# Scratch buffers shared with the Strassen operands, a longer ring of combined quarters, and a mix of seven-product and whole blocks in the late rows

A Trainium2 kernel in raw Bass, reviewed for correctness before it was run.

## The reference

~~~python
import numpy as np
import jax
import jax.numpy as jnp
def _softmax(x, axis=-1):
    return jax.nn.softmax(x, axis=axis)
def _gelu(x):
    return jax.nn.gelu(x, approximate=True)
def _silu(x):
    return jax.nn.silu(x)
def _sigmoid(x):
    return jax.nn.sigmoid(x)
def _layernorm(x, axis=-1, eps=1e-05):
    m = jnp.mean(x, axis=axis, keepdims=True)
    v = jnp.var(x, axis=axis, keepdims=True)
    return (x - m) / jnp.sqrt(v + eps)
def _scatter_add(tgt, idx, src, axis=0):
    return tgt.at[idx].add(src)
def _segment_sum(src, seg, n):
    return jax.ops.segment_sum(src, seg, n)
kernel_name = 'mk_adj_preln_d2_adj_r2_2010b6'
def setup_inputs(seed: int=0):
    np.random.seed(seed)
    _w = jnp.asarray
    def _rec_inputs():
        import jax
        import jax.numpy as jnp
        _gk = jax.random.key(seed)
        x = -0.000929 + 1 * jax.random.normal(jax.random.fold_in(_gk, 1), (8192, 64), jnp.float32)
        _a = jax.random.bernoulli(jax.random.fold_in(_gk, 2), 0.000244141, (8192, 8192))
        _a = jnp.logical_or(_a, jnp.swapaxes(_a, -1, -2))
        _a = jnp.logical_or(_a, jnp.eye(8192, dtype=bool))
        _af = _a.astype(jnp.float32)
        _af = _af * jax.random.uniform(jax.random.fold_in(_gk, 3), (8192, 8192), jnp.float32, 0.05, 1)
        adj = _af
        return (x, adj)
    x, adj = _rec_inputs()
    def _L0_gnn_setup():
        import jax, jax.numpy as jnp
        import numpy as np
        P_DROP = 0.1
        key = jax.random.key(seed)
        k1, k2, k3 = jax.random.split(key, 3)
        N, D = (8192, 64)
        x = jax.random.normal(k1, (N, D), dtype=jnp.float32)
        adj = jax.random.uniform(k2, (N, N), dtype=jnp.float32)
        u = jax.random.uniform(k3, (N, D), dtype=jnp.float32)
        return {'x': x, 'adj': adj, 'u': u}
    _L0_gnn_all = _L0_gnn_setup()
    _L0_gnn_in = {k: v for k, v in _L0_gnn_all.items() if k in ('u',)}
    del _L0_gnn_all
    def _L1_gnn_setup():
        import jax, jax.numpy as jnp
        import numpy as np
        N = 8192
        F_IN = 64
        F_OUT = 64
        key = jax.random.key(seed)
        k1, k2, k3 = jax.random.split(key, 3)
        inp = jax.random.normal(k1, (N, F_IN), dtype=jnp.float32)
        adj = jax.random.uniform(k2, (N, N), dtype=jnp.float32)
        limit = np.sqrt(6.0 / (F_IN + F_OUT)).astype(np.float32)
        W = jax.random.uniform(k3, (F_IN, F_OUT), dtype=jnp.float32, minval=-limit, maxval=limit)
        b = jnp.zeros((F_OUT,), dtype=jnp.float32)
        return {'input': inp, 'adj': adj, 'W': W, 'b': b}
    _L1_gnn_all = _L1_gnn_setup()
    _L1_gnn_in = {k: v for k, v in _L1_gnn_all.items() if k in ('W', 'b')}
    del _L1_gnn_all
    return {'x': x, 'adj': adj, 'L0_gnn_u': _L0_gnn_in['u'], 'L1_gnn_W': _L1_gnn_in['W'], 'L1_gnn_b': _L1_gnn_in['b']}
def reference(x, adj, L0_gnn_u, L1_gnn_W, L1_gnn_b):
    import jax
    import jax.numpy as jnp
    def _L0_gnn_ref(x, adj, u):
        import jax, jax.numpy as jnp
        import numpy as np
        P_DROP = 0.1
        keep = (u >= P_DROP).astype(x.dtype)
        x_drop = x * keep / (1.0 - P_DROP)
        return jnp.matmul(adj, x_drop)
    def _L1_gnn_ref(input, adj, W, b):
        import jax, jax.numpy as jnp
        import numpy as np
        N = 8192
        F_IN = 64
        F_OUT = 64
        h = input @ W
        out = adj @ h + b
        return out
    h = jnp.maximum(_layernorm(x, axis=-1), 0.0)
    x = x + _L0_gnn_ref(h, adj, L0_gnn_u)
    h = jnp.maximum(_layernorm(x, axis=-1), 0.0)
    x = x + _L1_gnn_ref(h, adj, L1_gnn_W, L1_gnn_b)
    return x
_drawn_inputs = setup_inputs
def setup_inputs(seed=0):
    import zlib
    import numpy as np
    out = dict(_drawn_inputs(seed))
    spreads = {'L1_gnn_b': (0.0, 0.1)}
    factors = {}
    for name, (base, spread) in spreads.items():
        noise = np.random.default_rng([zlib.crc32(name.encode()), seed]).standard_normal(out[name].shape)
        drawn = base * np.exp(spread * noise) if base else spread * noise
        out[name] = jnp.asarray(drawn.astype(out[name].dtype))
    for name, factor in factors.items():
        out[name] = (out[name] * factor).astype(out[name].dtype)
    return out
~~~

## The kernel before

This version passed the check below.

Parts that the change does not touch are left out, as marked.

~~~python
import concourse.bass as bass
from concourse import mybir
from contextlib import ExitStack
P = 128
N = 8192
D = 64
BLK = 512
BLOCKS = N // BLK
TILES = BLK // P
HALVES = 2
HALF_BLK = BLK // HALVES
HALF_TILES = TILES // HALVES
UNITS = BLOCKS + 1
PAIRS = BLOCKS // 2
KEPT = 2
SLOTS = 16
AHEAD_ROWS, AHEAD_TO = 2, BLOCKS
SEVEN_FROM = 4
SEVEN_LOAD, SEVEN_MADE, SEVEN_SETS, QUARTERS = 2, 3, 2, 4
SUM_BANKS, SEVEN_BANKS = 4, 2
STEP, BLOCK_LOAD, LANDING, MARGIN, H2_LEAD, SEVEN_OFF, LATE_OFF = 0.858, 2.49, 1.6, 8.0, 8.0, (12.0, 8.0), (14.0, 30.0)
PARTS = [(0, PAIRS // 2), (PAIRS // 2, PAIRS)]
PART_OF = [n for n, (p0, p1) in enumerate(PARTS) for _ in range(p0, p1)]
A11_B11, S2_T2, S1_T1, S4_B22, S3_T3 = (0, 0, 0), (0, 0, 1), (1, 0, 0), (0, 1, 0), (0, 1, 1)
BOTH_NODES = 2
TERMS = [(1, BOTH_NODES, A11_B11, True), (1, 1, S2_T2, True), (1, 1, S3_T3, True),
         (2, BOTH_NODES, A11_B11, True), (2, BOTH_NODES, S1_T1, True), (2, BOTH_NODES, S2_T2, True),
         (2, BOTH_NODES, S4_B22, False)]
SQ = 32
DROP = 0.1
EPS = 1e-05
class Load:
    def __init__(self, kind, i, k):
        self.kind, self.i, self.k = kind, i, k
        self.size = 0.5 if kind == "top" and i == 0 else 1.0
        self.first = self.until = None
    def offset(self, i):
        return i % 2 * HALF_TILES * BLK if self.kind == "top" and self.i else 0
class Item:
    def __init__(self, kind, operands, k, row=None, unit=None, tiles=range(TILES)):
        self.kind, self.operands, self.k, self.row, self.unit, self.tiles = kind, operands, k, row, unit, tiles
        self.steps = 2 if kind == "one" else 3.5 if kind == "seven" else len(tiles)
        self.needs = k + 2 if tiles.stop == TILES or k else 1
        self.sum = None
    def loads(self):
# ... lines 46 to 51 left out
def merged(queues, windows):
    total = sum(t.steps * STEP for q in queues for t in q)
    done, now, out = [0] * len(queues), 0.0, []
    while any(d < len(q) for d, q in zip(done, queues)):
        best = None
        for n, q in enumerate(queues):
            if done[n] == len(q):
                continue
            begin, end = windows[n][0], max(total - windows[n][1], windows[n][0] + 1.0)
            if now < begin and any(d < len(r) and now >= w[0] for d, r, w in zip(done, queues, windows)):
                continue
            at = begin + (end - begin) * (done[n] + 0.5) / len(q)
            if best is None or at < best[0]:
                best = (at, n)
        t = queues[best[1]][done[best[1]]]
        done[best[1]] += 1
        out.append(t)
        now += t.steps * STEP
    return out
class Order:
    def __init__(self):
        self.whole = {}
        self.left = [[Load("left", half, pair) for pair in range(PAIRS)] for half in range(HALVES)]
        self.top = [[Load("top", p, half) for p in range(PAIRS)] for half in range(HALVES)]
        self.waiting = []
    def operand(self, i, k):
        if i == 0:
            return i, [self.left[half][k // 2] for half in range(HALVES)]
        return i, [self.whole.setdefault((i, k), Load("whole", i, k))]
    def one(self, s, k):
        return Item("one", [self.operand(s, k)], k, s, s + 1)
    def both(self, s, k):
        whole = s < SEVEN_FROM or (s, k) == (BLOCKS - 1, BLOCKS - 2)
        return Item("both" if whole else "seven", [self.operand(s, k)], k, s, s + 1)
    def layer_1_of(self, s):
        far = [j for j in range(s, BLOCKS) if not stays(s, j)]
        near = [j for j in range(s, BLOCKS) if stays(s, j)]
        return [self.one(s, j) for j in far + near[::-1]]
    def layer_1_of_half(self, half):
        near = [pair for pair in range(PAIRS) if stays(0, 2 * pair)]
        far = [pair for pair in range(PAIRS) if not stays(0, 2 * pair)]
        return [Item("one", [(0, [self.left[half][pair]])], 2 * pair, 0, half)
                for pair in (near + far if half == 0 else far + near[::-1])]
    def layer_2_of(self, k, ones):
        late = []
        if k % 2 == 0:
            other = ones.pop(0)
            late.append(Item("mix", [self.operand(k, k), other.operands[0]], k, k + 1, k + 2))
            late[-1].k1 = other.k
        if 0 < k < BLOCKS - 1:
            late.append(self.both(k + 1, k))
        for p in range(PAIRS - 1, -1, -1):
            if 2 * p + 1 <= k:
                if stays(2 * p, k):
                    late.append(Item("pair", [self.operand(2 * p, k), self.operand(2 * p + 1, k)], k))
                else:
                    again = [(i, [Load("again", i, k)]) for i in (2 * p, 2 * p + 1)]
                    self.waiting.append((min(k + 2, BLOCKS), Item("pair", again, k)))
        return late
    def first_rows(self):
        items, kept, more, ready, here = [], [], [], [], set()
        array = transfer = 0.0
        self.taken = set()
        for unit in range(AHEAD_ROWS + HALVES):
            s = unit - 1
            if unit < HALVES:
                own = self.layer_1_of_half(unit)
            else:
                ones = self.layer_1_of(s)
# ... lines 121 to 123 left out
                own += ones
            if 1 <= unit <= HALVES:
                half = unit - 1
                for i in range(1, BLOCKS):
                    tiles = range(half * HALF_TILES, (half + 1) * HALF_TILES)
                    more.append(Item("ahead", [(i, [self.top[half][i // 2]])], 0, i, None, tiles))
                    self.taken.add((i, 0))
            if unit > HALVES:
                for i in range(s + 1, AHEAD_TO):
                    more.append(Item("ahead", [self.operand(i, s - 1)], s - 1, i))
            while own or any(t.unit == unit for t in kept + more):
                kept_now = [t for t in kept if t.needs <= len(ready) and ready[t.needs - 1] <= array]
                more_now = [t for t in more if ready[t.needs - 1] <= array]
                if kept_now and (array < transfer + BLOCK_LOAD + LANDING or not (own or more_now)):
                    t = kept_now[0]
                elif more_now and (not own or array < transfer + BLOCK_LOAD + LANDING + MARGIN):
                    t = more_now[0]
                elif own:
# ... lines 142 to 150 left out
                for load in t.loads():
                    if load not in here:
                        here.add(load)
                        transfer += BLOCK_LOAD * load.size
                        array = max(array, transfer + LANDING)
                array += t.steps * STEP
                items.append(t)
            ready.append(array + H2_LEAD)
        for t in [t for t in more if t.k == 0 and t.kind == "ahead"]:
            items.append(t)
            more.remove(t)
        return items, kept + [t for t in more if t.kind != "ahead"]
    def items(self):
        items, left = self.first_rows()
        for s in range(AHEAD_ROWS + 1, BLOCKS + 1):
            ones = self.layer_1_of(s)
            both = left + [self.both(s, j) for j in range(s - 1) if s < BLOCKS and (s, j) not in self.taken]
            left = []
            late = self.layer_2_of(s - 1, ones)
            again = [t for at, t in self.waiting if at <= s]
            if s == BLOCKS:
                items += [t for t in again if t.k < s - 1] + late + [t for t in again if t.k == s - 1]
            else:
                work = STEP * sum(t.steps for t in ones + both + late)
                loads = BLOCK_LOAD * (len(ones) + len(both) + 1)
                again = again[:max(0, int((0.97 * work - loads) / (2 * BLOCK_LOAD - 4 * STEP * 0.97)))]
                items += merged([both, ones, again, late], [SEVEN_OFF, (0, 0), (0, 0), LATE_OFF])
            self.waiting = [w for w in self.waiting if w[1] not in again]
        assert not self.waiting
        return items
def plan():
    items = Order().items()
    loads = []
    for n, t in enumerate(items):
        t.n = n
        for load in t.loads():
            if load.first is None:
                load.first = n
                loads.append(load)
            load.until = n
    sevens = [t for t in items if t.kind == "seven"]
    loads.sort(key=lambda load: load.first - (SEVEN_LOAD if items[load.first].kind == "seven" else 0))
    free, holder, count = [-1] * SLOTS, [None] * SLOTS, [0] * SLOTS
    for n, load in enumerate(loads):
        load.slot = min(range(SLOTS), key=lambda q: free[q])
        assert free[load.slot] < min(later.first for later in loads[n:]), "a block needs a slot that is still held"
        count[load.slot] += 1
        load.before, load.arrived = holder[load.slot], 16 * count[load.slot]
        holder[load.slot], free[load.slot] = load, load.until
    released = -1
    for load in loads:
        released = max(released, load.before.until if load.before else -1)
        load.released = released
    for n, t in enumerate(sevens):
        t.nth, t.set = n, n % SEVEN_SETS
        t.at = max(t.n - SEVEN_MADE, t.loads()[0].released, sevens[n - SEVEN_SETS].n if n >= SEVEN_SETS else 0)
        t.at_others = max(t.at, sevens[n - 1].n if n else 0)
        assert t.at_others < t.n
    unit_items = {m: [[], []] for m in range(UNITS)}
    for n, t in enumerate(items):
        if t.unit is not None:
            for half in range(2):
                if t.kind in ("one", "seven") or (t.kind == "both" and half != t.row % 2) \
                        or (t.kind == "mix" and half == 1):
                    unit_items[t.unit][half].append(n)
    unit_first = {m: {half: h[0] for half, h in enumerate(halves) if h} for m, halves in unit_items.items()}
    unit_last = {m: {half: h[-1] for half, h in enumerate(halves) if h} for m, halves in unit_items.items()}
    unit_end = {max(t.n for t in items if t.unit == m): m for m in range(UNITS)}
    sums, row_sum = [], {}
    for n, t in enumerate(items):
        if t.kind == "pair":
            t.sum = Sum(t.operands[0][0] // 2, None, n)
            sums.append(t.sum)
        elif t.kind == "mix":
            t.sum = Sum(t.k // 2, 0, n)
            sums.append(t.sum)
        elif t.kind == "ahead":
            t.sum = Sum(t.row // 2, t.row % 2, n)
            t.sum.ahead = t.row
            sums.append(t.sum)
        elif t.kind in ("both", "seven"):
            if (t.row, t.kind) not in row_sum:
                row_sum[t.row, t.kind] = Sum(t.row // 2, t.row % 2, n)
                row_sum[t.row, t.kind].seven = t.row if t.kind == "seven" else None
                sums.append(row_sum[t.row, t.kind])
            t.sum = row_sum[t.row, t.kind]
        if t.sum is not None:
            t.sum.last = n
    done, ahead_done, opened, seven_done = 0, {}, set(), {}
    for q in sorted(sums, key=lambda q: q.last):
        q.earlier = done
        halves = {(q.p, half) for half in ((0, 1) if q.half is None else (q.half,))}
        assert not halves & opened or halves <= opened
        q.opens = not halves & opened
        opened |= halves
        done += len(TERMS) if q.seven is not None else 1 if q.ahead is None else 2
        q.done = done
        if q.seven is not None:
            assert not q.opens
            seven_done[q.seven] = done
        if q.ahead is not None:
# ... lines 252 to 254 left out
    for q in sums:
        if q.seven is not None:
            q.before = q_before or max((r for r in bank_of[SUM_BANKS:] if r), key=lambda r: r.done)
            q_before = q
            continue
        q.bank = min(range(SUM_BANKS if q.last >= sevens[0].n else len(bank_free)), key=lambda b: bank_free[b])
        assert bank_free[q.bank] < q.first, "more open sums than banks"
        q.before = bank_of[q.bank]
        bank_free[q.bank], bank_of[q.bank] = q.last, q
    pair_end = {}
    for q in sums:
        pair_end[q.p] = max(pair_end.get(q.p, -1), q.last)
    finals = sorted(range(PAIRS), key=lambda p: pair_end[p])
    return items, loads, sums, sevens, ahead_done, seven_done, unit_first, unit_last, unit_end, pair_end, finals
def bass_gnn(nc, x, adj, u, wb, out):
    f32 = mybir.dt.float32
    ALU, ACT, AX = mybir.AluOpType, mybir.ActivationFunctionType, mybir.AxisListType
    (items, loads, sums, sevens, ahead_done, seven_done, unit_first, unit_last, unit_end, pair_end,
     finals) = plan()
    closing = {q.last: q for q in sums}
    final_of = {p: n for n, p in enumerate(finals)}
    final_end = {pair_end[p]: p for p in finals}
    END = len(items)
    assert sorted(ahead_done) == list(range(1, BLOCKS))
    last = items[-1]
    assert last.kind == "pair" and last.sum.first == last.sum.last == END - 1 and finals[-1] == last.sum.p
    def last_bank(part):
        return (last.sum.bank + part) % SUM_BANKS
    def nodes_of(part):
        return slice(part * BLK // 2, (part + 1) * BLK // 2)
    def row_of(m):
        return max(0, m - 1)
    def tile_of(k, j):
        return (k // 2 * TILES + j) * 2 + k % 2
    def unit_tiles(m):
        tiles = width(m) // P
        at = tile_of(row_of(m), m * HALF_TILES if m < HALVES else 0)
        return slice(at, at + 2 * tiles - 1, 2)
    def width(m):
        return HALF_BLK if m < HALVES else BLK
    with ExitStack() as ctx:
        def sb(name, shape, dt=f32):
            return ctx.enter_context(nc.sbuf_tensor(name, shape, dt))
        def sem(name):
            return ctx.enter_context(nc.semaphore(name))
        blocks = sb("blocks", [P, SLOTS, TILES * BLK])
        features = sb("features", [P, N // P, 2 * D])
        x1 = sb("x1", [P, PAIRS, BLK])
        acc = sb("acc", [P, PAIRS, BLK])
        centring = sb("centring", [P, 2 * D])
        w_twice = sb("w_twice", [P, D + 1])
        bias = w_twice[:, D:D + 1]
        eps = sb("eps", [P, 2])
        quarters = sb("quarters", [P, QUARTERS, TILES // 2, HALF_BLK])
        mixed = sb("mixed", [P, SEVEN_SETS, 4, TILES // 2, D])
        square = sb("square", [P, N // P])
        dev = sb("dev", [P, N // P])
        total2 = sb("total2", [P, TILES])
        square2 = sb("square2", [P, TILES])
        dev2 = sb("dev2", [P, TILES])
        turned = sb("turned", [P, TILES, D])
        u_sb = acc[:, :, :].rearrange("p a (t d) -> p (a t) d", d=D)
        row_sums = ctx.enter_context(nc.psum_tensor("row_sums", [P, 2, BLK], f32))
        banks = ctx.enter_context(nc.psum_tensor("banks", [P, SUM_BANKS + SEVEN_BANKS, BLK], f32))
        centred = [banks[:, n, :] for n in range(SUM_BANKS + SEVEN_BANKS)] + [row_sums[:, 1, :]]
        centred = [bank.rearrange("p (t d) -> p t d", d=D) for bank in centred]
        block_arrived = [sem(f"block_arrived{n}") for n in range(SLOTS)]
        x_arrived = [sem(f"x_arrived{n}") for n in range(len(PARTS))]
        u_arrived = [sem(f"u_arrived{n}") for n in range(len(PARTS))]
        weights_arrived = sem("weights_arrived")
        cleared = sem("cleared")
        centring_made = sem("centring_made")
        warm = sem("warm")
        x_centred = sem("x_centred")
        x_squared = sem("x_squared")
        x_summed = sem("x_summed")
        x_dev = sem("x_dev")
        x_scale = sem("x_scale")
        keep_scaled = sem("keep_scaled")
        xd_ready = sem("xd_ready")
        used = sem("used")
        row_summed = sem("row_summed")
        row_turned = sem("row_turned")
        row_placed = sem("row_placed")
        row_placed_act = sem("row_placed_act")
        seven_made = sem("seven_made")
        seven_mixed = sem("seven_mixed")
        last_summed = sem("last_summed")
# ... lines 343 to 353 left out
        def final_banks(n):
            return row_sums if n % 2 else banks[:, SUM_BANKS:SUM_BANKS + 2, :]
        def quarter(t, nodes, tiles):
            tile_rows = blocks[:, t.loads()[0].slot, :].rearrange("p (t n) -> p t n", n=BLK)
            return tile_rows[:, tiles * 2:tiles * 2 + 2, nodes * HALF_BLK:(nodes + 1) * HALF_BLK]
        def combined(t, n):
            return quarters[:, (3 * t.nth + n) % QUARTERS, :, :]
        def features_of(t, tiles, layer):
            at = tile_of(t.k, 2 * tiles)
# ... lines 363 to 373 left out
        def _(sp):
# ... lines 375 to 378 left out
            for load in loads:
# ... lines 380 to 384 left out
                elif load.kind == "top" and i == 0:
                    at = HALF_TILES * BLK
                    to, of = blocks[:, slot, 0:at], adj[BLOCKS, :, k * at:(k + 1) * at]
                elif load.kind == "top":
                    to, of = blocks[:, slot, :], adj[(2 * i + k) * BLOCKS, :, :]
                elif i == 0:
                    to = blocks[:, slot, :].rearrange("p (h c) -> p h c", h=HALVES)
                    of = adj[0:BLOCKS].rearrange("(h a) p (b c) -> a b p h c", h=HALVES, b=2)[k // 2, k % 2]
                else:
                    to, of = blocks[:, slot, :], adj[i * BLOCKS + k, :, :]
                sp.dma_start(to, of).then_inc(block_arrived[slot], 16)
            for n, p in enumerate(finals[:-1]):
# ... lines 397 to 405 left out
        def _(pool):
# ... lines 407 to 409 left out
            pool.dma_start(w_twice[D:P, :], wb).then_inc(weights_arrived, 16)
            nc.gpsimd.memset(centring[:, :], 0.0).then_inc(centring_made, 1)
            pool.wait_ge(centring_made, 1)
            for n in range(2):
                half = centring[(1 - n) * D:(2 - n) * D, n * D:(n + 1) * D]
                nc.gpsimd.memset(half, -1.0 / D).then_inc(centring_made, 1)
            for n in range(2):
                pool.wait_ge(centring_made, 3 + n)
                nc.gpsimd.affine_select(out=centring[:, :], in_=centring[:, :], compare_op=ALU.not_equal,
                                        fill=1.0 - 1.0 / D, base=(2 * n - 1) * D, pattern=[[-1, 2 * D]],
                                        channel_multiplier=1).then_inc(centring_made, 1)
        @block.scalar
        def _(act):
# ... lines 423 to 426 left out
            def deviation_x(p):
                t = pair_tiles(p)
                act.wait_ge(x_summed, p + 1)
                nc.scalar.activation(dev[:, t], square[:, t], ACT.Sqrt, bias=eps[:, 1:2],
                                     scale=(1.0 - DROP) ** 2 / D).then_inc(x_dev, 1)
            act.wait_ge(cleared, 2)
            nc.scalar.activation(dev[:, 0:1], eps[:, 0:1], ACT.Sqrt).then_inc(warm, 1)
            act.wait_ge(warm, 1)
            for p in range(PAIRS):
                squares_x(p)
                deviation_x(p)
            for m in range(UNITS):
# ... lines 439 to 445 left out
                for a in range(P // SQ):
                    nc.scalar.activation(turned[a * SQ:(a + 1) * SQ, 0:tiles, SQ:D], part[:, :, a, :], ACT.Copy)\
                        .then_inc(row_placed_act, 1)
                if m == 0:
# ... lines 450 to 455 left out
        def _(dve):
            def sum_squares_x(p):
                t = pair_tiles(p)
                dve.wait_ge(x_squared, p + 1)
                nc.vector.tensor_reduce(square[:, t], features[:, t, D:2 * D], AX.X, ALU.add).then_inc(x_summed, 1)
            def scale_x(p):
                t = pair_tiles(p)
                dve.wait_ge(x_dev, p + 1)
                nc.vector.reciprocal(square[:, t], dev[:, t]).then_inc(x_scale, 1)
                dve.wait_ge(x_scale, p + 1)
                dve.wait_ge(u_arrived[PART_OF[p]], 16)
                nc.vector.scalar_tensor_tensor(
                    out=u_sb[:, t, :], in0=u_sb[:, t, :], scalar=DROP,
                    in1=square[:, t].unsqueeze(2).to_broadcast([P, 2 * TILES, D]), op0=ALU.is_ge, op1=ALU.mult)\
                    .then_inc(keep_scaled, 1)
            def drop_x(p):
                dve.wait_ge(keep_scaled, p + 1)
                nc.vector.scalar_tensor_tensor(
                    out=features[:, pair_tiles(p), 0:D], in0=x_centred_of(p), scalar=0.0,
                    in1=u_sb[:, pair_tiles(p), :], op0=ALU.max, op1=ALU.mult).then_inc(xd_ready, 1)
            h2_steps, row_steps = [0], [0]
            def link2(instruction):
# ... lines 478 to 480 left out
            def unit_of_layer_1(m):
                s, tiles = row_of(m), width(m) // P
                shape = [P, tiles, D]
                mine, sums_of_row = turned[:, 0:tiles, :], x1_of(m)
                mean, var, std = total2[:, 0:tiles], square2[:, 0:tiles], dev2[:, 0:tiles]
                power = row_sums[:, m % 2, 0:tiles * D].rearrange("p (t d) -> p t d", d=D)
                dve.wait_ge(used, max(unit_last[m].values()) + 1)
                if s:
                    dve.wait_ge(sum_added, max(ahead_done[s], seven_done.get(s, 0)))
                for half in unit_last[m]:
                    row_steps[0] += 1
# ... lines 492 to 501 left out
                for a in range(P // SQ):
                    nc.vector.tensor_copy(turned[a * SQ:(a + 1) * SQ, 0:tiles, 0:SQ], part[:, :, a, :])\
                        .then_inc(row_placed, 1)
                dve.wait_ge(row_placed, (m + 1) * (P // SQ))
# ... lines 506 to 509 left out
                link2(nc.vector.tensor_tensor(power, mine, mine, ALU.mult))
                nc.vector.tensor_reduce(var, power, AX.X, ALU.add).then_inc(h2_summed, 1)
                dve.wait_ge(h2_dev, m + 1)
                link2(nc.vector.reciprocal(var, std))
                nc.vector.scalar_tensor_tensor(
                    out=features[:, unit_tiles(m), D:2 * D], in0=mine, scalar=0.0,
                    in1=var.unsqueeze(2).to_broadcast(shape), op0=ALU.max, op1=ALU.mult)\
                    .then_inc(h2_ready, 1)
            def make_quarters(t):
                a11, a12, a21, a22 = (quarter(t, nodes, tiles) for nodes in range(2) for tiles in range(2))
                b11, b12, b21, b22 = (features_of(t, tiles, layer) for tiles in range(2) for layer in (1, 2))
                t1, t2, t3, t4 = (mixed[:, t.set, n, :, :] for n in range(4))
                dve.wait_ge(h2_ready, t.needs)
                if t.nth >= SEVEN_SETS:
                    dve.wait_ge(used, sevens[t.nth - SEVEN_SETS].n + 1)
                nc.vector.tensor_tensor(t1, b12, b11, ALU.subtract).then_inc(seven_mixed, 1)
                nc.vector.tensor_tensor(t3, b22, b12, ALU.subtract).then_inc(seven_mixed, 1)
                dve.wait_ge(seven_mixed, 4 * t.nth + 1)
                nc.vector.tensor_tensor(t2, b22, t1, ALU.subtract).then_inc(seven_mixed, 1)
                dve.wait_ge(seven_mixed, 4 * t.nth + 3)
                nc.vector.tensor_tensor(t4, b21, t2, ALU.subtract).then_inc(seven_mixed, 1)
                dve.wait_ge(block_arrived[t.loads()[0].slot], t.loads()[0].arrived)
                nc.vector.tensor_tensor(combined(t, 0), a21, a22, ALU.add).then_inc(seven_made, 1)
                nc.vector.tensor_tensor(a21, a11, a21, ALU.subtract).then_inc(seven_made, 1)
            def make_other_quarters(t):
                a11, a12 = (quarter(t, 0, tiles) for tiles in range(2))
                s1, s2, s4 = (combined(t, n) for n in range(3))
                if t.nth:
                    dve.wait_ge(used, sevens[t.nth - 1].n + 1)
                dve.wait_ge(seven_made, 4 * t.nth + 1)
                nc.vector.tensor_tensor(s2, s1, a11, ALU.subtract).then_inc(seven_made, 1)
                dve.wait_ge(seven_made, 4 * t.nth + 3)
                nc.vector.tensor_tensor(s4, a12, s2, ALU.subtract).then_inc(seven_made, 1)
            def add_seven(q):
                dve.wait_ge(used, q.last + 1)
                for n, (layer, nodes, (bank, half, column), shared) in enumerate(TERMS):
                    if n == 0:
                        dve.wait_ge(sum_added, q.earlier)
                    elif TERMS[n - 1][0] == layer:
                        dve.wait_ge(sum_added, q.earlier + n)
                    at = q.half if layer == 2 else 1 - q.half
                    to = (acc if layer == 2 else x1)[at * D:(at + 1) * D, q.p, :]
                    found = banks[half * D:(half + 1) * D, SUM_BANKS + bank, :]
                    if nodes != BOTH_NODES:
                        to, found = to[:, nodes_of(nodes)], found[:, nodes_of(column)]
                    elif shared:
                        to = to.rearrange("p (h c) -> p h c", h=2)
                        found = found[:, nodes_of(column)].unsqueeze(1).to_broadcast([D, 2, HALF_BLK])
                    nc.vector.tensor_tensor(to, to, found, ALU.add).then_inc(sum_added, 1)
            def add_sum(q):
                at = slice(0, P) if q.half is None else slice(q.half * D, (q.half + 1) * D)
                dve.wait_ge(used, q.last + 1)
                if q.earlier:
                    dve.wait_ge(sum_added, q.earlier)
                else:
                    dve.wait_ge(xd_ready, PAIRS)
                mine = acc[at, q.p, :]
# ... lines 567 to 585 left out
                    .then_inc(finished_taken, 1)
            for p in range(PAIRS + 1):
                if p < PAIRS:
                    sum_squares_x(p)
                if p:
                    scale_x(p - 1)
                    drop_x(p - 1)
            def add_last(part):
                dve.wait_ge(last_summed, part + 1)
                dve.wait_ge(sum_added, last.sum.earlier + part)
                mine = acc[:, last.sum.p, nodes_of(part)]
                nc.vector.tensor_tensor(mine, mine, banks[:, last_bank(part), nodes_of(part)], ALU.add)\
                    .then_inc(sum_added, 1)
            def last_pair_of_rows(part):
                mine = x1[:, last.sum.p, nodes_of(part)]
                dve.wait_ge(finished_ready, PAIRS + part)
                nc.vector.tensor_tensor(mine, mine, final_banks(PAIRS - 1 + part)[:, 0, 0:BLK // 2], ALU.add)\
                    .then_inc(finished_taken, 1)
            for n in range(END - 1):
                if n in closing:
                    (add_sum if closing[n].seven is None else add_seven)(closing[n])
                for t in sevens:
                    if t.at == n:
                        make_quarters(t)
                    if t.at_others == n:
                        make_other_quarters(t)
                if n - 1 in unit_end:
                    unit_of_layer_1(unit_end[n - 1])
                if n - 1 in final_end:
                    pair_of_rows(final_end[n - 1])
            add_last(0)
            if END - 2 in final_end:
                pair_of_rows(final_end[END - 2])
            add_last(1)
            last_pair_of_rows(0)
            last_pair_of_rows(1)
        @block.tensor
        def _(pe):
            def arrived(t):
                for load in t.loads():
                    if load.first == t.n:
                        pe.wait_ge(block_arrived[load.slot], load.arrived)
            def pieces(operand, k, j):
                i, loads = operand
                if i:
                    at = loads[0].offset(i) + (j % HALF_TILES if loads[0].kind == "top" else j) * BLK
                    return [(slice(0, BLK), blocks[:, loads[0].slot, at:at + BLK])]
                found = []
                for half in range(HALVES):
                    at = ((half if loads[0].kind == "again" else k % 2) * TILES + j) * HALF_BLK
# ... lines 636 to 639 left out
            def layer_1(t, operand, k, j, half, last):
                at = slice(half * D, (half + 1) * D)
                (nodes, tile), = pieces(operand, k, j)
                start, started[t.unit, half] = not started[t.unit, half], True
                return nc.tensor.matmul(row_sums[at, t.unit % 2, nodes], features[:, tile_of(k, j), 0:D], tile,
                                        start=start, stop=last and t.n == unit_last[t.unit][half],
                                        skip_group_check=t.row >= SEVEN_FROM)
            def layer_1_of_half_row(t):
                load = t.operands[0][1][0]
                for j in range(2 * TILES):
                    half, at = j % 2, j * HALF_BLK
                    done = nc.tensor.matmul(row_sums[half * D:(half + 1) * D, t.unit % 2, 0:HALF_BLK],
                                            features[:, tile_of(t.k + j // TILES, j % TILES), 0:D],
                                            blocks[:, load.slot, at:at + HALF_BLK],
                                            start=j < 2 and t.n == unit_first[t.unit][half],
                                            stop=j >= 2 * TILES - 2 and t.n == unit_last[t.unit][half])
                return done
            def layer_1_ahead(t, j, half):
# ... lines 658 to 673 left out
            def seven(t):
                a11, a12, s3, a22 = (quarter(t, nodes, tiles) for nodes in range(2) for tiles in range(2))
                s1, s2, s4 = (combined(t, n) for n in range(3))
                b11, b12, b21, b22 = (features_of(t, tiles, layer) for tiles in range(2) for layer in (1, 2))
                t1, t2, t3, t4 = (mixed[:, t.set, n, :, :] for n in range(4))
                opens, closes = t.n == t.sum.first, t.n == t.sum.last
                def product(to, of, by, j, first=False):
# ... lines 681 to 684 left out
                def of_layer_1(half, nodes, of, by, j):
                    nc.tensor.matmul(row_sums[half * D:(half + 1) * D, t.unit % 2, nodes_of(nodes)], by[:, j, :],
                                     of[:, j, :], start=not started[t.unit, half], stop=t.n == unit_last[t.unit][half],
                                     skip_group_check=True)
                    started[t.unit, half] = True
                pe.wait_ge(seven_mixed, 4 * t.nth + 4)
                for j in range(2):
                    product(A11_B11, a11, b11, j, first=True)
                    of_layer_1(1, 1, a22, t4, j)
                for j in range(2):
                    of_layer_1(j, 0, a12, b21, j)
                pe.wait_ge(seven_made, 4 * t.nth + 2)
                for j in range(2):
                    product(S1_T1, s1, t1, j, first=True)
                    product(S3_T3, s3, t3, j, first=True)
                pe.wait_ge(seven_made, 4 * t.nth + 4)
                for j in range(2):
                    product(S2_T2, s2, t2, j)
                    done = product(S4_B22, s4, b22, j)
                return done
            def lower(t, j):
# ... lines 706 to 709 left out
            def multiply(t):
                s, m = t.row, t.unit
                if m is not None and m >= 2 and t.n == min(unit_first[m].values()):
                    pe.wait_ge(h2_ready, m - 1)
# ... lines 714 to 744 left out
            def finish_pair(p):
                n = final_of[p]
                if n == 0:
                    pe.wait_ge(weights_arrived, 32)
                    pe.wait_ge(sum_added, max(seven_done.values()))
                if n >= 2:
                    pe.wait_ge(rows_ready, 2 * (n - 1))
# ... lines 752 to 802 left out
def kernel(x, adj, L0_gnn_u, L1_gnn_W, L1_gnn_b):
# ... lines 804 to 820 left out
    args = [nc.dram_tensor(f"in_{name}", a.shape, mybir.dt.from_np(a.dtype), kind="ExternalInput").ap()
            for name, a in arrays.items()]
    out = nc.dram_tensor("out", (P, PAIRS, BLK), mybir.dt.float32, kind="ExternalOutput").ap()
# ... lines 824 to 828 left out
~~~

## The change

The change makes the second combined quarter, S2, early, together with S1 and S3, so that only S4 still waits for the previous seven-product block. The ring of quarters grows from four to five for this, and the space comes from placing `turned`, `centring`, `square` and `dev` inside `mixed`. From row 11 on, some blocks go back to plain whole products, spread evenly over the row, to balance VectorE against TensorE. A plan-time assertion states the condition under which the shared space is safe.

~~~diff
--- before.py
+++ after.py
@@ -15,9 +15,9 @@
 KEPT = 2
 SLOTS = 16
 AHEAD_ROWS, AHEAD_TO = 2, BLOCKS
 SEVEN_FROM = 4
-SEVEN_LOAD, SEVEN_MADE, SEVEN_SETS, QUARTERS = 2, 3, 2, 4
+SEVEN_LOAD, SEVEN_MADE, SEVEN_SETS, QUARTERS, SEVENS = 2, 3, 2, 5, 10
 SUM_BANKS, SEVEN_BANKS = 4, 2
 STEP, BLOCK_LOAD, LANDING, MARGIN, H2_LEAD, SEVEN_OFF, LATE_OFF = 0.858, 2.49, 1.6, 8.0, 8.0, (12.0, 8.0), (14.0, 30.0)
 PARTS = [(0, PAIRS // 2), (PAIRS // 2, PAIRS)]
 PART_OF = [n for n, (p0, p1) in enumerate(PARTS) for _ in range(p0, p1)]
@@ -80,9 +80,10 @@
         return i, [self.whole.setdefault((i, k), Load("whole", i, k))]
     def one(self, s, k):
         return Item("one", [self.operand(s, k)], k, s, s + 1)
     def both(self, s, k):
-        whole = s < SEVEN_FROM or (s, k) == (BLOCKS - 1, BLOCKS - 2)
+        spread = k * max(0, s - SEVENS) // s != (k + 1) * max(0, s - SEVENS) // s
+        whole = s < SEVEN_FROM or spread or (s, k) == (BLOCKS - 1, BLOCKS - 2)
         return Item("both" if whole else "seven", [self.operand(s, k)], k, s, s + 1)
     def layer_1_of(self, s):
         far = [j for j in range(s, BLOCKS) if not stays(s, j)]
         near = [j for j in range(s, BLOCKS) if stays(s, j)]
@@ -203,10 +204,10 @@
         load.released = released
     for n, t in enumerate(sevens):
         t.nth, t.set = n, n % SEVEN_SETS
         t.at = max(t.n - SEVEN_MADE, t.loads()[0].released, sevens[n - SEVEN_SETS].n if n >= SEVEN_SETS else 0)
-        t.at_others = max(t.at, sevens[n - 1].n if n else 0)
-        assert t.at_others < t.n
+        t.at_last = max(t.at, sevens[n - 1].n if n else 0)
+        assert t.at_last < t.n
     unit_items = {m: [[], []] for m in range(UNITS)}
     for n, t in enumerate(items):
         if t.unit is not None:
             for half in range(2):
@@ -215,8 +216,9 @@
                     unit_items[t.unit][half].append(n)
     unit_first = {m: {half: h[0] for half, h in enumerate(halves) if h} for m, halves in unit_items.items()}
     unit_last = {m: {half: h[-1] for half, h in enumerate(halves) if h} for m, halves in unit_items.items()}
     unit_end = {max(t.n for t in items if t.unit == m): m for m in range(UNITS)}
+    assert all(t.at >= max(n for n, m in unit_end.items() if m < t.unit) + 2 for t in sevens)
     sums, row_sum = [], {}
     for n, t in enumerate(items):
         if t.kind == "pair":
             t.sum = Sum(t.operands[0][0] // 2, None, n)
@@ -300,20 +302,19 @@
         blocks = sb("blocks", [P, SLOTS, TILES * BLK])
         features = sb("features", [P, N // P, 2 * D])
         x1 = sb("x1", [P, PAIRS, BLK])
         acc = sb("acc", [P, PAIRS, BLK])
-        centring = sb("centring", [P, 2 * D])
         w_twice = sb("w_twice", [P, D + 1])
         bias = w_twice[:, D:D + 1]
         eps = sb("eps", [P, 2])
         quarters = sb("quarters", [P, QUARTERS, TILES // 2, HALF_BLK])
         mixed = sb("mixed", [P, SEVEN_SETS, 4, TILES // 2, D])
-        square = sb("square", [P, N // P])
-        dev = sb("dev", [P, N // P])
         total2 = sb("total2", [P, TILES])
         square2 = sb("square2", [P, TILES])
         dev2 = sb("dev2", [P, TILES])
-        turned = sb("turned", [P, TILES, D])
+        turned = mixed[:, 0, 0:2, :, :].rearrange("p n t d -> p (n t) d")
+        centring = mixed[:, 1, 0, :, :].rearrange("p t d -> p (t d)")
+        square, dev = mixed[:, 1, 1, 0, :], mixed[:, 1, 1, 1, :]
         u_sb = acc[:, :, :].rearrange("p a (t d) -> p (a t) d", d=D)
         row_sums = ctx.enter_context(nc.psum_tensor("row_sums", [P, 2, BLK], f32))
         banks = ctx.enter_context(nc.psum_tensor("banks", [P, SUM_BANKS + SEVEN_BANKS, BLK], f32))
         centred = [banks[:, n, :] for n in range(SUM_BANKS + SEVEN_BANKS)] + [row_sums[:, 1, :]]
@@ -530,17 +531,16 @@
                 nc.vector.tensor_tensor(t4, b21, t2, ALU.subtract).then_inc(seven_mixed, 1)
                 dve.wait_ge(block_arrived[t.loads()[0].slot], t.loads()[0].arrived)
                 nc.vector.tensor_tensor(combined(t, 0), a21, a22, ALU.add).then_inc(seven_made, 1)
                 nc.vector.tensor_tensor(a21, a11, a21, ALU.subtract).then_inc(seven_made, 1)
-            def make_other_quarters(t):
-                a11, a12 = (quarter(t, 0, tiles) for tiles in range(2))
-                s1, s2, s4 = (combined(t, n) for n in range(3))
+                dve.wait_ge(seven_made, 4 * t.nth + 1)
+                nc.vector.tensor_tensor(combined(t, 1), combined(t, 0), a11, ALU.subtract).then_inc(seven_made, 1)
+            def make_last_quarter(t):
                 if t.nth:
                     dve.wait_ge(used, sevens[t.nth - 1].n + 1)
-                dve.wait_ge(seven_made, 4 * t.nth + 1)
-                nc.vector.tensor_tensor(s2, s1, a11, ALU.subtract).then_inc(seven_made, 1)
                 dve.wait_ge(seven_made, 4 * t.nth + 3)
-                nc.vector.tensor_tensor(s4, a12, s2, ALU.subtract).then_inc(seven_made, 1)
+                nc.vector.tensor_tensor(combined(t, 2), quarter(t, 0, 1), combined(t, 1), ALU.subtract)\
+                    .then_inc(seven_made, 1)
             def add_seven(q):
                 dve.wait_ge(used, q.last + 1)
                 for n, (layer, nodes, (bank, half, column), shared) in enumerate(TERMS):
                     if n == 0:
@@ -606,10 +606,10 @@
                     (add_sum if closing[n].seven is None else add_seven)(closing[n])
                 for t in sevens:
                     if t.at == n:
                         make_quarters(t)
-                    if t.at_others == n:
-                        make_other_quarters(t)
+                    if t.at_last == n:
+                        make_last_quarter(t)
                 if n - 1 in unit_end:
                     unit_of_layer_1(unit_end[n - 1])
                 if n - 1 in final_end:
                     pair_of_rows(final_end[n - 1])
~~~

## The check

The check is the build for the chip, then a run in the instruction-level simulator with its race detector on. The run must end, and the outputs must be finite and agree with the reference within bounds. The ways it can end:

A. it passes
B. a data race: two accesses to the same memory (SBUF, PSUM or DRAM) that nothing orders, a PSUM bank conflict among them
C. a semaphore race: a wait that different increments can meet, or an increment or clear that is not ordered with a wait and can change what the wait sees
D. deadlock or hang: instructions wait on each other for ever, whether the build finds the cycle, the simulator stops, or the run times out
E. NaN or inf turns up in an output or on the way
F. wrong values: finite, but they differ from the reference by more than the check allows
G. a read of memory that was never written or still holds another tile's data, or an access out of bounds
H. the build refuses the kernel: no space, an operand or instruction that the hardware rules do not allow, or a check of the builder such as low-precision accumulation
I. the chip stops the program with an error

## The review, before the run

**SBUF space.** `quarters` grows by 2 × 256 × 4 = 2048 bytes per partition. The four removed tensors free 512 + 256 + 256 + 1024 = 2048. The total stays near 211,260 bytes, under the roughly 208 KiB (212,992) that the Trainium skill's SBUF page gives as usable. The view shapes fit: `turned` is [P, 4, 64], `centring` [P, 128], `square` and `dev` [P, 64].

**Ring of quarters.** Slots are `(3 * t.nth + n) % 5`.
- S1 of block n takes the slot of S2 of block n-2, and S2 takes that of S4 of n-2. `make_quarters` waits on `used` for `sevens[t.nth - SEVEN_SETS]`.
- S4 takes the slot of S1 of block n-1, and `make_last_quarter` waits for `sevens[t.nth - 1]`. Safe.

**Counts of `seven_made`.** S1, S3, S2 and S4 give 4·nth + 1 to + 4. TensorE waits for +2 before S1 and S3, and +4 before S2 and S4. The count breaks if `make_quarters` of n+1 precedes `make_last_quarter` of n. But `at` of n+1 is at least `at` of n and at least `sevens[n-1].n`, so it is never below `at_last` of n. On a tie the loop runs block n first.

**`turned` over t1 and t2 of set 0.** This is the main risk.
- Operands to scratch: `unit_of_layer_1(m)` begins with `dve.wait_ge(used, max(unit_last[m].values()) + 1)`. Every seven of the unit is in `unit_last`, so TensorE has finished reading. ScalarE's part of `turned` should follow VectorE's turn; its wait is in omitted lines.
- Scratch to operands: unit m is normalised in iteration `unit_end + 1`, and the assertion demands `t.at >= ... + 2`. `make_quarters` therefore comes later on VectorE. For small k the `h2_ready` wait orders nothing new, leaving a same-engine read-then-write. The passing code already has one: S1 reads `a21`, and the next instruction overwrites it.

**Does the assertion hold?** All sevens of row s are in group s, after unit s has ended. With `t.n - 3`, at least four items must precede the group's first seven. `SEVEN_OFF` holds that queue for 12 µs while others have work.
- Rows 4 to 12 have at least four `one` items.
- Row 13 has two and row 14 has two, plus four and five repeated pairs.
- Row 15 has none, but five repeated pairs of 3.43 µs. Four of them reach 13.7 µs, so `t.at` is at least 1 past a unit end at -1: exactly enough.

**`centring`, `square`, `dev` over set 1.** The visible uses are all in preparing x. The first write to set 1 waits on `h2_ready`, which follows `x_centred`, `x_squared` and `x_dev`.

**Rows mixing `both` and `seven`.** `row_sum` is keyed by row and kind, so each kind has its own sum. Row 15 already had both.
- Banks: one long sum plus single-item sums fit in four banks, and an assertion checks it.
- `row_sums`: sevens never write half 0, nodes 256 to 511. `one` items cover it up to row 14, and the retained whole block (15, 14) covers it in row 15. A partial start is sound, since the skill's PSUM page says a start clears bits over the whole bank and written quadrants.
- `unit_of_layer_1` still waits on `seven_done`.

**Deadlock.** Besides VectorE's own earlier increments, `make_quarters` waits only for items at or before `t.at` and for loads released by then. The new assertion also keeps a unit's normalisation from being queued behind it.

**Numerics.** The Winograd identities are unchanged and fewer blocks use them.

**Least trusted place.** The `turned` alias is ordered by the plan, and the bound above leaves zero margin in row 15. Second is `last_bank(1)`: long sums change the bank rotation, and the TensorE wait before that bank is in omitted lines. Some wait was already needed there, most naturally on all earlier sums.

A 82%, B 7%, C 2%, D 3%, E 0.5%, F 2%, G 1%, H 2%, I 0.5%.

Forecast: A.

## The result

The version failed with a data race.

~~~text
RaceCondition: Single-core race (core 0)
WRITE(mixed) without proper synchronization with prior op READ(mixed) which is DVE instruction #189, but this WRITE is only synchronized with DVE instructions through #188.
Prior Instruction I-1350 : DVE TensorScalarPtr wait:S[h2_step]>=20 out=[dt.float32@features_set+1216:[[8192, 128], [256, 4], [1, 64]]] in=[dt.float32@mixed_set:[[1024, 128], [1, 256]], 0, dt.float32@square2_set:[[4, 128], [1, 4], [0, 64]]] op0=AluOpType.max reverse0=False op1=AluOpType.mult reverse1=False apply_transpose=False is_tensor_scalar_addr=False is_scalar_tensor_tensor=True is_tensor_tensor_scan=False negate_second_output=False  update:S[h2_ready]++1
Current Instruction I-1352 : DVE TensorTensor wait:S[h2_ready]>=4 out=[dt.float32@mixed_set:[[1024, 128], [1, 128]]] in=[dt.float32@features_set+1088:[[8192, 128], [256, 2], [1, 64]], dt.float32@features_set+1024:[[8192, 128], [256, 2], [1, 64]]] op=AluOpType.subtract  update:S[seven_mixed]++1
~~~

## The repair

A later version passed the same check. Against the failing version:

~~~diff
--- before.py
+++ after.py
@@ -514,19 +514,19 @@
                 link2(nc.vector.reciprocal(var, std))
                 nc.vector.scalar_tensor_tensor(
                     out=features[:, unit_tiles(m), D:2 * D], in0=mine, scalar=0.0,
                     in1=var.unsqueeze(2).to_broadcast(shape), op0=ALU.max, op1=ALU.mult)\
                     .then_inc(h2_ready, 1)
             def make_quarters(t):
                 a11, a12, a21, a22 = (quarter(t, nodes, tiles) for nodes in range(2) for tiles in range(2))
                 b11, b12, b21, b22 = (features_of(t, tiles, layer) for tiles in range(2) for layer in (1, 2))
                 t1, t2, t3, t4 = (mixed[:, t.set, n, :, :] for n in range(4))
-                dve.wait_ge(h2_ready, t.needs)
+                dve.wait_ge(h2_ready, t.unit)
                 if t.nth >= SEVEN_SETS:
                     dve.wait_ge(used, sevens[t.nth - SEVEN_SETS].n + 1)
                 nc.vector.tensor_tensor(t1, b12, b11, ALU.subtract).then_inc(seven_mixed, 1)
                 nc.vector.tensor_tensor(t3, b22, b12, ALU.subtract).then_inc(seven_mixed, 1)
                 dve.wait_ge(seven_mixed, 4 * t.nth + 1)
                 nc.vector.tensor_tensor(t2, b22, t1, ALU.subtract).then_inc(seven_mixed, 1)
                 dve.wait_ge(seven_mixed, 4 * t.nth + 3)
                 nc.vector.tensor_tensor(t4, b21, t2, ALU.subtract).then_inc(seven_mixed, 1)
                 dve.wait_ge(block_arrived[t.loads()[0].slot], t.loads()[0].arrived)
~~~

## Why

**The two instructions.** The prior instruction I-1350 is the last one of `unit_of_layer_1`. It is the `scalar_tensor_tensor` that reads `mine`, a view of `turned`, and raises `h2_ready`.

Its output starts at `features_set+1216`. A tile of `features` is 128 floats wide, so 1216 is tile 9, columns from 64. `tile_of(k, j)` gives 9 for k = 3, j = 0. So this is unit m = 4 (row 3), and its increment brings `h2_ready` to 5, since unit m makes it m + 1.

The current instruction I-1352 is the first of `make_quarters`, `nc.vector.tensor_tensor(t1, b12, b11, ALU.subtract)`. It reads tile 8, layer 2 and layer 1, so t.k = 2. Its block belongs to row 4, unit 5: sevens start at `SEVEN_FROM = 4`, and unit 5's own normalisation comes later.

**The shared bytes.** The change set `turned = mixed[:, 0, 0:2, :, :]...`, which is t1 and t2 of set 0. I-1350 reads floats 0 to 255 of `mixed`, and I-1352 writes floats 0 to 127.

**The wait.** I-1352 waits with `dve.wait_ge(h2_ready, t.needs)`, and `needs` is k + 2 = 4. Four is reached when unit 3 is done. Unit 4's last read is announced by the fifth increment, which I-1352 does not wait for.

The tool counts I-1350 as DVE #189 and finds ordering only through #188. That agrees with I-1350's own wait on `h2_step>=20`, which covers the reciprocal before it but not I-1350 itself.

The shortfall is not peculiar to this block. The group's `both` items have k up to s − 2, so `needs` is at most s while the unit is s + 1. Among the sevens, only the block (k + 1, k) from `layer_2_of` has `needs` equal to its unit.

**Why the assertion did not help.** `t.at >= ... + 2` places the write after the read in VectorE's program. That is issue order. It does not make VectorE wait until the read is finished.

Before the change, `turned` had its own tensor. `needs` only had to protect the reads of `features`, and for that it was sufficient.

**The repair.** Its one line waits for `t.unit`, here 5. That is the increment of I-1350, so the read is complete before t1 is written. It still covers the features, since k + 2 never exceeds s + 1. It cannot hang VectorE on its own later instruction, because the assertion puts every earlier unit's normalisation first.

This is a real ordering, not a silenced check. For sevens of set 1 the stronger wait is not needed for `turned`.

The five-slot ring, `SEVENS`, `make_last_quarter` and the other three aliases stay as they were in the version that passes. They are not the cause of this message.

**What is not settled.** The message shows one pair only, so which later rows would also have been reported is unknown. Both passing versions contain S1 reading `a21` and the next instruction overwriting it with no wait between. Why the detector accepts that pair is not shown. A visible difference is that both of its instructions use the same access pattern, while here a read of 256 elements meets a write of 128.

## On a chip

Harm on a chip is not shown. The Trainium skill's page "VectorE: DVE Perf Modes" warns that consecutive VectorE instructions with no semaphore between them are unsafe for a write followed by a read, but it measures no read followed by a write. The code gives only the issue order on one engine, so the result might be right there without being guaranteed.

## The review in hindsight

The review found the right alias, called it the main risk and the least trusted place, and then dismissed the exact hazard: "For small k the `h2_ready` wait orders nothing new, leaving a same-engine read-then-write. The passing code already has one: S1 reads `a21`, and the next instruction overwrites it."

One accepted pair was taken as a general licence. The two were not compared: the `a21` pair has equal patterns, while `turned` is read over 256 elements and t1 covers 128. Nothing shown says that the detector excuses same-engine order.

"Small k" was also too weak. The numbers were at hand: for row 4, k = 2, `needs` is 4 and the unit is 5. With k up to s − 2, every seven of that queue waits for fewer increments than its unit number, and so for too few when it writes set 0 unless something else orders it.

The effort went instead into whether the assertion's margin of 2 holds in row 15. That margin concerns issue order only. It named the alias and chose A, with 7% on B; the announced doubt about row 15 was not the fault.

## What to carry to other kernels

When a scratch buffer is laid over another buffer, list the last reader of the old use and the first writer of the new, and find the semaphore increment by which that reader's completion is waited for. Compute the awaited count for a real case, since a wait sized for the data dependence may stop one increment short of the reuse. A plan-time assertion about program order on one engine is not a completion wait. One unsynchronised pair that passes the race check does not show that a pair with other access patterns will.
